# A change to a kernel

A Trainium2 kernel in Tile. Each change is traced through the code before it is run; then its result is given, and at the end why.

## The inputs

From the reference program:

~~~python
kernel_name = 'mk_adj_resnorm_d4_adj_512_b3d574'
~~~

The reference program's inputs, by name, type and shape:

~~~text
x: float32 [3327, 512]
adj: int32 [3327, 3327]
L0_gnn_W: float32 [8, 512, 64]
L0_gnn_a: float32 [8, 128]
L1_gnn_W_nb: float32 [512, 512]
L1_gnn_b_nb: float32 [512]
L1_gnn_W_line: float32 [512, 512]
L1_gnn_b_line: float32 [512]
L2_gnn_W: float32 [512, 512]
L2_gnn_a: float32 [1, 8, 128]
L3_gnn_W: float32 [512, 512]
L3_gnn_a: float32 [256, 1]
~~~

## The kernel

This version passes the check below. Parts that the changes do not touch are left out, as marked.

~~~python
from contextlib import ExitStack
import concourse.bass as bass
import concourse.tile as tile
from concourse import mybir
from concourse._compat import with_exitstack
F32 = mybir.dt.float32
F32R = mybir.dt.float32r
BF = mybir.dt.bfloat16
F8 = mybir.dt.float8e4
I32 = mybir.dt.int32
AF = mybir.ActivationFunctionType
ALU = mybir.AluOpType
# ... lines 13 to 15 left out
P = 128
# ... lines 17 to 34 left out
):
    nc = tc.nc
    N, F = x.shape
    NT = (N + P - 1) // P
# ... lines 39 to 41 left out
    NS = F // P
    HALF = NT // 2
    FW = F // 2
    assert F == 512 and NT % 2 == 0 and N < NP and NT < 32
    IW = HALF * P
    NA = (HALF + 1) // 2
    WA, WB = NA * P, IW - NA * P
    CUTS = ((0, WA // 2), (WA // 2, WA), (WA, WA + WB // 2), (WA + WB // 2, IW))
    assert WA // 2 <= 512
    PIECES = (0, 48, 72, 32)
    EARLY = 10
    QUADS = [(s, min(4, HALF - s)) for s in range(0, HALF, 4)]
# ... lines 54 to 56 left out
    qp = ctx.enter_context(tc.tile_pool(name="q", bufs=2, space=PSUM))
    ident = const.tile([P, P], F32, name="ident")
# ... lines 59 to 76 left out
    eps = const.tile([P, 1], F32, name="eps")
# ... lines 78 to 83 left out
    c1w = const.tile([P, 2, 2, 4], F32, name="c1w")
# ... lines 85 to 94 left out
    rec = const.tile([P, NT, 8], F32, name="rec")
# ... lines 96 to 101 left out
    mask_at = []
# ... lines 103 to 125 left out
        mv = pool.tile([P, 4, 2], F32, name="mv")
        rs = pool.tile([P, 4, 2], F32, name="rs")
# ... lines 128 to 140 left out
        H, D = layer.H, layer.D
        ys, xs, steps = [], [], []
        def load():
            for t in range(t0, t0 + n):
                xr = xpool.tile([P, F], F32, name="xr", tag="hb") if xpool else \
                    pool.tile([P, F], F32, name="xr", bufs=xbufs)
# ... lines 147 to 151 left out
        def divide(s):
            h = ys[s]
            ins = nc.vector.tensor_tensor(h.rearrange("p (h d) -> p h d", h=H), h.rearrange("p (h d) -> p h d", h=H),
                                          rec[:, t0 + s, :H].rearrange("p (h e) -> p h e", e=1).to_broadcast([P, H, D]),
                                          op=ALU.mult)
            if pinned and t0 > 2:
                tc.keep_in_program_order(ins)
            if layer.elu:
                e = pool.tile([P, F], F32, name="e", bufs=ebufs)
                ins = nc.scalar.activation(e, h, AF.Exp)
                if pinned and layer.li == 2 and (t0, s) == (2, 0):
                    tc.keep_in_program_order(ins)
                xs.append(e)
# ... lines 165 to 180 left out
        ys, steps = finish_steps(*a)
# ... lines 182 to 184 left out
    class Layer:
# ... lines 186 to 196 left out
            self.rc = pool.tile([P, NT, H], F32, name="rc")
            self.qc = pool.tile([P, NT, H], F32, name="qc")
            self.sc = pool.tile([P, NT, H], F32, name="sc")
            self.bi = pool.tile([P, NT, H], F32, name="bi")
        def piece_columns(self, pool):
            HS = self.HS
            self.sden = pool.tile([P, NT, 88 * HS], BF, name="sden")
            nc.gpsimd.memset(self.sden, 0.0)
            self.sm = pool.tile([P, NT, 32 * HS], BF, name="sm")
# ... lines 206 to 211 left out
                pt = ps.tile([P, FC, P], F32, name="pt")
# ... lines 213 to 217 left out
        def project2(self, pool, bank, wsb, xT, t):
            H, D = self.H, self.D
# ... lines 220 to 235 left out
        def mean(self, pool, bank, wsb):
# ... lines 237 to 239 left out
            for e in range(2):
                pm = bank(e)
                for c in range(FC):
                    nc.tensor.matmul(pm[:, :FW], xm[:, c:c + 1].to_broadcast([P, P]), wsb[:, c, e, :FW],
                                     start=c == 0, stop=c == FC - 1)
                nc.scalar.mul(ms[:, e * FW:(e + 1) * FW], pm[:, :FW], 1.0 / N)
            nc.sync.dma_start(out=self.vd[NP - 1:NP, :], in_=ms[0:1, :])
# ... lines 247 to 253 stand in the diff
            def clamp():
                ins = nc.vector.tensor_scalar(rc, rc, RCLAMP, -RCLAMP, op0=ALU.min, op1=ALU.max)
                if pinned:
                    tc.keep_in_program_order(ins)
                nc.scalar.activation(rc, rc, AF.Exp, scale=ALPHA - 1.0)
            def quad(s0, n):
                t0 = half * HALF + s0
                pr = qp.tile([P, 4 * P], F32, name="pr", tag="q")
                for s in range(n):
                    nc.tensor.transpose(pr[:H, s * P:(s + 1) * P], self.rc[:, t0 + s, :], ident)
                rr = pool.tile([H, 4 * P], F32, name="rr", tag=tag, bufs=bufs)
                nc.scalar.copy(rr[:, :n * P], pr[:H, :n * P])
                nc.sync.dma_start(out=self.rd[:, t0 * P:(t0 + n) * P], in_=rr[:, :n * P])
            def scales():
                nc.scalar.activation(qc, qc, AF.Exp, scale=1.0 - ALPHA)
                nc.vector.tensor_scalar(sc.bitcast(I32), qc.bitcast(I32), 0x7F800000, None,
                                        op0=ALU.bitwise_and)
# ... lines 271 to 304 stand in the diff
            return [r_]
        def wide_rows(self, ring, u):
            r_ = ring.pop(0)
            ring.append(r_)
            r_ = r_[0].tile([P, 2, IW], F32, name=r_[1])
            if u.wide:
                nc.gpsimd.dma_start(out=r_.rearrange("p k i -> p (k i)"), in_=self.rd[u.h:u.h + 1, :].to_broadcast([P, NP]))
            else:
                for k in range(2):
# ... lines 314 to 319 stand in the diff
            i0 = half * IW
            heads = list(range(s * HS, (s + 1) * HS))
            rb, self.first_rows = self.first_rows or self.rows(rp, half, s), None
            started, self.started = self.started, {}
            po = [po_p.tile([P, 512], F32, name=f"po{c}") for c in range(4)]
            if s == 0:
                self.pd = [po_p.tile([P, 512], F32, name=f"pd{c}") for c in range(2)]
                self.seen = set()
            pd, seen = self.pd, self.seen
            def den(j0, ys):
                def go(c, j, k, e, lhsT, rhs, w_, last):
                    kk = 2 * e + (k if HS == 2 else j % 2)
# ... lines 332 to 339 left out
                if s == (j0 // 2 % NS if HS == 2 else 0):
                    for j, c, k, e in order:
                        a_, w_ = part(c, e)
                        go(c, j0 + j, k, e, self.sm[:, j0 + j, 32 * k:32 * k + 32],
                           mask_at[0](j0 + j, i0 + a_, w_), w_, False)
                o = PIECES[s] - 8 * s
                for j, c, k, e in order:
                    a_, w_ = part(c, e)
# ... lines 348 to 371 stand in the diff
                    for k in range(HS):
                        nc.tensor.matmul(po[c][k * D:(k + 1) * D, :z - a_], vj[:, j % 2, k * D:(k + 1) * D],
                                         ts[k][:, a_:z], start=j == 0, stop=j == NT - 1)
                late.append(ys)
                if j % 4 == 0 and j > 0:
                    for j_ in (j - 4, j - 2):
                        den(j_, [late.pop(0), late.pop(0)])
                if background:
                    background.pop(0)()
                if aside:
                    aside.pop(0)()
            if ending:
# ... lines 384 to 390 stand in the diff
            by_dma = HS == 1 and not final
            for c, (a_, z) in enumerate(CUTS):
                if by_dma:
                    nc.vector.transpose(ob[:, a_:z], po[c][:, :z - a_])
                elif c or HS == 2:
                    nc.scalar.copy(ob[:, a_:z], po[c][:, :z - a_])
                else:
                    nc.vector.tensor_copy(ob[:, a_:z], po[c][:, :z - a_])
            start(1)
            t0 = half * HALF
            def transposed(s0, n):
                pt = qp.tile([P, 4, P], F32, name="pt", tag="q")
                for q in range(n):
                    nc.tensor.transpose(pt[:, q, :], ob[:, (s0 + q) * P:(s0 + q + 1) * P], ident)
                if final:
                    return final(s, s0, n, pt)
                if HS == 2 and half == 1 and s == NS - 1 and n < 4:
                    hb = vp.tile([P, n, P], F32, name="hb", tag="vj")
                elif HS == 2 and half == 1 and s == NS - 1 and s0 >= 8:
                    hb = sp.tile([P, 4, P], F32, name="hb", tag="db", bufs=1)
                else:
                    hb = sp.tile([P, 4, P], F32, name="hb")
                nc.scalar.copy(hb[:, :n], pt[:, :n])
                nc.sync.dma_start(out=hd[(t0 + s0) * P:(t0 + s0 + n) * P, s * P:(s + 1) * P]
                                  .rearrange("(t p) f -> p t f", p=P), in_=hb[:, :n])
# ... lines 416 to 431 left out
            db = sp.tile([P, WA], F32, name="db", bufs=1)
# ... lines 433 to 451 left out
                def place(eng=nc.gpsimd):
                    pes = yp.tile([P, HALF, 2, 2, NS], F32, name="pes", tag="y")
                    held.append(pes)
                    for kk in range(4):
                        q0, nq = (0, NA) if kk < 2 else (NA, HALF - NA)
                        src = dd[32 * kk:32 * kk + 32, :4 * nq].rearrange("i (q m) x -> m i q x", m=4)
                        for m in range(4):
                            ins = eng.dma_start(out=pes[32 * m:32 * m + 32, q0:q0 + nq, kk % 2]
                                                .rearrange("p q o s -> p q (o s)"), in_=src[m])
                            if end and kk + m == 0:
                                tc.keep_in_program_order(ins)
# ... lines 463 to 487 left out
            def sums():
                pe = po[0][:, :2 * HALF * H].rearrange("p (q o h) -> p q o h", q=HALF, o=2) if final else \
                    qp.tile([P, HALF, 2, H], F32, name="pe", tag="q")
                held.append(pe)
                for q in range(HALF):
                    e = int(q >= NA)
                    cc = c1[:, :, 8 * e:8 * e + 8] if HS == 2 else c1w[:, :, e, :]
                    nc.tensor.matmul(pe[:, q, :, :], db[:, (q - e * NA) * P:(q - e * NA + 1) * P], cc,
                                     start=True, stop=True)
            def reciprocals():
                pv = held[0].rearrange("p t o (k s) -> p t o k s", k=HS)
                for k in range(HS):
                    ins = nc.vector.tensor_tensor(r_[:, :, k, ss], pv[:, :, 0, k, ss], rc[:, :, k, ss], op=ALU.mult)
                    if HS == 2:
# ... lines 502 to 518 stand in the diff
                    tc.tile_pool(name="at_s", bufs=2, reuse_waits="tile") as sp, \
                    tc.tile_pool(name="at_po", bufs=1, space=PSUM, reuse_waits="tile") as po_p:
                pools = (tp, yp, vp, rp, sp, po_p)
                jobs = []
                aside = list(aside)
                self.started = {}
                units = [(half, s) for half in range(2) for s in range(NS)] + [None]
                for n, (half, s) in enumerate(units[:-1]):
                    if extra:
# ... lines 528 to 535 stand in the diff
                    f()
    class Unit:
        def __init__(self, group, pos, of, half=None, head=None):
            self.group, self.pos, self.of = group, pos, of
            self.wide, self.half, self.h = half is None, half, head
            self.slot = head // 2
            self.parity = head % 2
            self.first, self.last = pos == 0, pos == of - 1
# ... lines 544 to 552 left out
    def unit8(self, pools, n, ring, background, aside, ending=None):
        tp, yp, vp, sp, po_p = pools
        u = UNITS[n]
        D = self.D
        rb, self.first_rows = self.first_rows or self.wide_rows(ring, u), None
        po = [po_p.tile([P, 512], F32, name=f"po{c}") for c in range(4)]
# ... lines 559 to 564 left out
        pd, seen = self.pd, self.seen
        f0 = u.h * D
        FV = D if u.wide else 2 * D
# ... lines 568 to 586 left out
        def weights(j, t, y, k):
            if u.wide:
                h, to, yo, ro, m = u.h, *(a.rearrange("p k i -> p (k i)") for a in (t, y, rb)), mask_at[0](j, 0, NP)
            else:
                h, to, yo, ro, m = u.h + k, t[:, k, :], y[:, k, :], rb[:, k, :], mask_at[0](j, u.base(k), IW)
            nc.vector.scalar_tensor_tensor(to, ro, self.qc[:, j, h:h + 1], m, op0=ALU.max, op1=ALU.mult)
            nc.scalar.activation(yo, to, AF.Sigmoid, bias=self.bi[:, j, h:h + 1],
                                 scale=self.sc[:, j, h:h + 1], saturate=False)
        made = {}
        late = []
        for j in range(NT):
            if j % 2 == 0:
                vj = vp.tile([P, 2, FV], F32, name="vj")
# ... lines 600 to 623 left out
        ob = sp.tile([P, IW], F32, name="ob", bufs=1)
        for c, (a_, z) in enumerate(CUTS):
            nc.scalar.copy(ob[:, a_:z], po[c][:, :z - a_])
        def transposed(s0, n_):
            pt = qp.tile([P, 4, P], F32, name="pt", tag="q")
            for q in range(n_):
                nc.tensor.transpose(pt[:, q, :], ob[:, (s0 + q) * P:(s0 + q + 1) * P], ident)
            if end and n_ < 4:
                hb = vp.tile([P, n_, P], F32, name="hb", tag="vj")
            elif end and s0 >= 8:
                hb = sp.tile([P, 4, P], F32, name="hb", tag="db", bufs=1)
            else:
                hb = sp.tile([P, 4, P], F32, name="hb")
            nc.scalar.copy(hb[:, :n_], pt[:, :n_])
            for k in range(2 if u.wide else 1):
                w_ = D if u.wide else 2 * D
                r0 = u.base(k) + s0 * P
                nc.sync.dma_start(out=hd[r0:r0 + n_ * P, f0:f0 + w_].rearrange("(t p) f -> p t f", p=P),
                                  in_=hb[:, :n_, k * w_:(k + 1) * w_])
        nothing = lambda: None
        jobs = [nothing, nothing]
        for s0, n_ in QUADS:
# ... lines 646 to 648 left out
        slots = slice(1, NS) if u.wide else slice(0, 1)
# ... lines 650 to 652 left out
        db = sp.tile([P, WA], F32, name="db", bufs=1)
# ... lines 654 to 659 left out
            def sums():
                pe = qp.tile([P, HALF, 2, 2 * NS], F32, name="pe", tag="q")
                held.append(pe)
                for q in range(HALF):
                    e = int(q >= NA)
                    nb = WB // 2 // P
                    x_ = q * P if not e else (q - NA) // nb * (WA // 2) + (q - NA) % nb * P
                    nc.tensor.matmul(pe[:, q, :, :], db[:, x_:x_ + P], c1[:, :, 8 * e:8 * e + 8], start=True, stop=True)
# ... lines 668 to 702 left out
        held = []
        def place(pool):
            pes = pool.tile([P, HALF, 2, 2, NS], F32, name="pes", tag="pes", bufs=1)
            held.append(pes)
            for kk in range(4):
                q0, nq = (0, NA) if kk < 2 else (NA, HALF - NA)
                src = dd[32 * kk:32 * kk + 32, :4 * nq].rearrange("i (q m) x -> m i q x", m=4)
                for m in range(4):
                    ins = nc.sync.dma_start(out=pes[32 * m:32 * m + 32, q0:q0 + nq, kk % 2]
                                            .rearrange("p q o s -> p q (o s)"), in_=src[m])
                    if kk + m == 0:
                        tc.keep_in_program_order(ins)
# ... lines 715 to 727 left out
        self.late = [place, lambda pool: finish_sums()]
        return jobs
    def attention8(self, ring, extra, aside, ending):
        with tc.tile_pool(name="at_t", bufs=3, reuse_waits="tile") as tp, \
                tc.tile_pool(name="at_y", bufs=3, reuse_waits="tile") as yp, \
                tc.tile_pool(name="at_v", bufs=3, reuse_waits="tile") as vp, \
                tc.tile_pool(name="at_s", bufs=2, reuse_waits="tile") as sp, \
                tc.tile_pool(name="at_po", bufs=1, space=PSUM, reuse_waits="tile") as po_p:
# ... lines 736 to 747 left out
        i0 = q * QW
# ... lines 749 to 755 left out
        i0 = q * QW
# ... lines 757 to 761 left out
    def mask_steps(pool, pieces, lag, on_act, pinned, ahead=0):
        held = []
        def step(k):
            if k < len(pieces):
                held.append(mask_load(pool, *pieces[k], nc.scalar if k < ahead else nc.sync))
            if k >= lag:
                ins = mask_set(held[k - lag], *pieces[k - lag], on_act=(k - lag) in on_act)
                if pinned:
                    tc.keep_in_program_order(ins)
                held[k - lag] = None
        return [lambda k=k: step(k) for k in range(len(pieces) + lag)]
    def count_jobs(pool, half):
        jobs = []
        for s0, n in QUADS:
# ... lines 776 to 784 left out
            def none(i0=i0, w_=w_, held=held):
                ct = pool.tile([P, 4 * P], BF, name="ct", tag="hb")
                nc.scalar.copy(ct[:, :w_], held["p"][:, :w_])
                pn = qp.tile([P, 4 * P], F32, name="pn", tag="q")
                nc.tensor.matmul(pn[:, :w_], below, ct[:, :w_], start=True, stop=True)
                nc.vector.tensor_scalar(ct[:, :w_], pn[:, :w_], 128.0, None, op0=ALU.min)
                nc.sync.dma_start(out=ctd[:, i0:i0 + w_], in_=ct[:NT + 1, :w_])
                nb = pool.tile([P, 4 * P], F8, name="nb", tag="hb")
                nc.vector.tensor_scalar(nb[:, :w_], ct[:, :w_], 0.0, None, op0=ALU.is_equal, saturate=False)
                nc.sync.dma_start(out=mask0[P - 1:P, NT - 1, i0:i0 + w_], in_=nb[NT:NT + 1, :w_])
# ... lines 795 to 801 stand in the diff
        def start(self):
            self.early = self.pools.enter_context(tc.tile_pool(name="mk_a", bufs=1, side="right", reuse_waits="tile"))
            self.tiles = {j: self.early.tile([P, NP], F8, name=f"mk{j}") for j in range(self.FIRST)}
        def rest(self):
            pool = self.pools.enter_context(tc.tile_pool(name="mk_b", bufs=1, reuse_waits="tile"))
            for j in range(self.FIRST, NT):
                self.tiles[j] = pool.tile([P, NP], F8, name=f"mk{j}")
        def load(self, j, half, eng=nc.sync):
            hs = slice(half * IW, (half + 1) * IW)
            ins = eng.dma_start(out=self.tiles[j][:, hs], in_=md[j * P:(j + 1) * P, hs])
# ... lines 812 to 815 left out
    mask_tiles = MaskTiles()
    def sage(first, first_pool, xin, prev, nxt, wsrc, dst, ring):
# ... lines 818 to 821 left out
        RING, AHEAD, FIRST = 16, 8, 8
        with tc.tile_pool(name="sg_z", bufs=1, reuse_waits="tile") as zp, \
                tc.tile_pool(name="sg_k", bufs=1, reuse_waits="tile") as kpa, \
                tc.tile_pool(name="sg_m", bufs=2, reuse_waits="tile") as mbp, \
                tc.tile_pool(name="sg_c", bufs=3, reuse_waits="tile") as cyp:
# ... lines 827 to 874 left out
            with tc.tile_pool(name="sa_w", bufs=1, reuse_waits="tile") as wp, \
                    tc.tile_pool(name="sa", bufs=2, reuse_waits="tile") as fp, \
                    tc.tile_pool(name="sa_t", bufs=2, reuse_waits="tile") as sp, \
# ... lines 878 to 883 left out
                    pt = ps.tile([P, FC, P], F32, name="pt")
# ... lines 885 to 915 left out
                        pt = ps.tile([P, FC, P], F32, name="pt")
# ... lines 917 to 945 left out
            with tc.tile_pool(name="sb_w", bufs=1, reuse_waits="tile") as wp, \
                    tc.tile_pool(name="sb_k", bufs=1, reuse_waits="tile") as kpb, \
                    tc.tile_pool(name="sb", bufs=1, reuse_waits="tile") as sp, \
                    tc.tile_pool(name="sb_ps", bufs=1, space=PSUM, reuse_waits="tile") as ps, \
                    tc.tile_pool(name="sb_pk", bufs=1, space=PSUM, reuse_waits="tile") as pkp:
# ... lines 951 to 978 left out
                for b in range(len(blocks)):
                    t0, i0 = blocks[b]
                    for s in range(G):
# ... lines 982 to 993 left out
                        if t0 + s == 0:
                            tc.keep_in_program_order(nc.vector.tensor_copy(
                                wsb[:, :, :, FW:], wa[nxt.li].rearrange("p c (e h) -> p c e h", e=2)))
                        y = output(acc, t0 + s)
                        held = {}
                        def job1(y=y, t=t0 + s, held=held):
                            held["xT"] = nxt.project1(sp, ps, y, t, t < NT - 2)
                        def job2(t=t0 + s, held=held):
# ... lines 1002 to 1007 stand in the diff
                            mask_tiles.load(j, 0, nc.gpsimd)
                        nxt.first_rows = nxt.wide_rows(ring, UNITS[0])
                while jobs:
                    jobs.pop(0)()
                nxt.mean(sp, bank, wsb)
    def third(first):
        with tc.tile_pool(name="col3", bufs=1) as cp:
            rp = mask_tiles.early.tile([P, 2, IW], F32, name="rba")
            L3.columns(cp)
            L3.more_columns(cp)
            sums = ExitStack()
            L3.piece_columns(sums.enter_context(tc.tile_pool(name="more3", bufs=1, side="right")))
            with tc.tile_pool(name="p_w", bufs=1, reuse_waits="tile") as wp, \
                    tc.tile_pool(name="p", bufs=3, reuse_waits="tile") as pp, \
                    tc.tile_pool(name="p_f", bufs=2, reuse_waits="tile") as fp, \
                    tc.tile_pool(name="p_ps", bufs=2, space=PSUM, reuse_waits="tile") as ps:
# ... lines 1024 to 1038 left out
                for t0 in range(0, NT, 2):
                    ys = ahead
# ... lines 1041 to 1043 left out
                    for s, y in enumerate(ys):
                        t = t0 + s
                        store_tile(x3, y, t, nc.sync)
                        xT = L3.project1(pp, ps, y, t)
                        if s == 0 and groups:
                            ahead, steps = groups.pop(0)
                            for f in steps:
                                f()
                        if pend:
                            L3.project2(pp, bank, wsb, *pend)
                        pend = (xT, t)
# ... lines 1055 to 1061 stand in the diff
                L3.project2(pp, bank, wsb, *pend)
                L3.mean(pp, bank, wsb)
            with tc.tile_pool(name="f3", bufs=2) as fp, tc.tile_pool(name="f4", bufs=1) as gp:
                g = gp.tile([P, HALF, F], F32, name="g")
                st = gp.tile([P, HALF, 2, 6], F32, name="st4")
                mv = gp.tile([P, HALF, 2], F32, name="mv4")
                rs = gp.tile([P, HALF, 2], F32, name="rs4")
                FB = F - P
# ... lines 1070 to 1072 left out
                def later(s):
                    jobs = []
                    if s == 0:
                        jobs += [none] * 12
                        for t0 in range(0, HALF, 2):
                            ys, steps = finish_steps(fp, x3, L3, t0, min(2, HALF - t0), 2, together=True)
# ... lines 1079 to 1094 left out
                def first_slots(q0, n):
                    y = g[:, q0:q0 + n, :2 * P]
                    xe = []
                    def divide():
                        xr = fp.tile([P, 2, 2 * P], F32, name="xr")
                        nc.gpsimd.dma_start(out=xr[:, :n], in_=x3[(HALF + q0) * P:(HALF + q0 + n) * P, :2 * P]
                                            .rearrange("(q p) f -> p q f", p=P))
                        for q in range(q0, q0 + n):
                            yq = g[:, q, :2 * P].rearrange("p (h d) -> p h d", d=P)
                            nc.vector.tensor_tensor(yq, yq, rec[:, HALF + q, :2].rearrange("p (h e) -> p h e", e=1)
                                                    .to_broadcast([P, 2, P]), op=ALU.mult)
                        e = fp.tile([P, 2, 2 * P], F32, name="e")
                        nc.scalar.activation(e[:, :n], y, AF.Exp)
                        xe.extend((xr, e))
                    def add():
                        xr, e = xe
                        nc.vector.scalar_tensor_tensor(xr[:, :n], e[:, :n], 1.0, xr[:, :n], op0=ALU.min, op1=ALU.add)
                        nc.vector.scalar_tensor_tensor(y, y, 0.0, xr[:, :n], op0=ALU.max, op1=ALU.add)
                    return [divide, add]
                def final(s, q0, n, pt):
                    qs = slice(q0, q0 + n)
                    if s < 2:
# ... lines 1117 to 1171 stand in the diff
        layer.sm1 = a.rearrange("p c x -> p (c x)")[:, :4 * HALF].rearrange("p (t o k) -> p t o k", o=2, k=2)
    fin0 = ExitStack()
    f0 = fin0.enter_context(tc.tile_pool(name="fin0", bufs=1, side="right"))
    with tc.tile_pool(name="mask0", bufs=1, reuse_waits="tile") as mp0, \
            tc.tile_pool(name="col0", bufs=1) as cp, \
            tc.tile_pool(name="at_r0", bufs=1, reuse_waits="tile") as rp:
        ring = [(rp, "rba")]
        mask0 = mp0.tile([P, NT, NP], F8, name="mask")
# ... lines 1180 to 1183 left out
        with tc.tile_pool(name="p_w", bufs=1, reuse_waits="tile") as wp, \
                tc.tile_pool(name="p", bufs=3, reuse_waits="tile") as pp, \
                tc.tile_pool(name="p_r", bufs=8, reuse_waits="tile") as rw0, \
                tc.tile_pool(name="p_ps", bufs=2, space=PSUM, reuse_waits="tile") as ps:
# ... lines 1188 to 1221 left out
            for t in range(1, NT):
# ... lines 1223 to 1228 left out
                if t == HALF + 1:
                    L0.prepare(pp, 0)
                    L0.cut(pp, 0)
                if t == NT - 6:
                    L0.first_rows = L0.wide_rows(ring, UNITS[0])
            L0.project2(pp, bank, wsb, *pend)
            for f in msteps:
                f()
# ... lines 1237 to 1244 stand in the diff
                jobs = []
                for li, wT, a in ((2, w2T, a2), (3, w3T, a3)):
                    held = {}
                    jobs += [lambda k=k, li=li, wT=wT, a=a, held=held:
                             attend(f0, "h", wa[li], wT, a, k, held) for k in range(FC)]
                return jobs
            if n == 3:
                return [lambda t=t: tc.keep_in_program_order(
# ... lines 1253 to 1255 left out
        rest = ExitStack()
        rawp = rest.enter_context(tc.tile_pool(name="raw", bufs=2))
        ring.insert(0, (rest.enter_context(tc.tile_pool(name="at_s0", bufs=1, reuse_waits="tile")), "rbb"))
# ... lines 1259 to 1263 left out
        attention8(L0, ring, first_jobs, [lambda n=n: some(n) for n in range(len(msteps) * 3 // 4 + 1)],
                     ending=lambda sp: ends.extend(finish(f0, x, L0, 0, 2, 2, nc.sync, None, sp)))
        rest.close()
    with tc.tile_pool(name="col2", bufs=1) as cp:
# ... lines 1268 to 1271 left out
        with tc.tile_pool(name="fin2", bufs=1, side="right") as f2:
            ends = []
            mask_at[0] = mask_tiles.at
            mask_tiles.rest()
            with tc.tile_pool(name="at_r2", bufs=1, reuse_waits="tile") as rp, \
                    tc.tile_pool(name="more2", bufs=1, reuse_waits="tile") as mp:
                ring.insert(0, (rp, "rbb"))
# ... lines 1279 to 1286 stand in the diff
                        mask_tiles.load(j + mask_tiles.FIRST, 0)
                    mask_tiles.load(j, 1)
                attention8(L2, ring, second_jobs, [lambda j=j: reload(j) for j in range(NT)],
                           ending=lambda sp: ends.extend(finish(f2, x2, L2, 0, 2, 2, nc.sync, None, sp, 1)))
            third(ends)
        mask_tiles.pools.close()
def _layout(inputs):
# ... lines 1294 to 1318 left out
    arrays, args = {}, []
# ... lines 1320 to 1329 left out
~~~

## The check

Each version is built for the chip and then run in the instruction-level simulator with its race detector on. The run must end, and the outputs must be finite and agree with the reference within bounds. A version can fail by a data race, a semaphore race, a deadlock, NaN or inf, wrong values, a read of memory that it has not written, or a refusal by the build. The simulator fills memory that was never written with NaN and refuses most reads of bytes that still belong to an earlier tile. Tile gives a tile its slot at its first write; tiles of one tag take their slots in the order in which the code first writes them, while other ready work may be reordered; a deadlock over slots is found when the kernel is built.

## Change 1, to the kernel above

~~~diff
--- before.py
+++ after.py
@@ -247,7 +247,7 @@
         def prepare(self, *args, **kwargs):
             for f in self.prepare_steps(*args, **kwargs):
                 f()
-        def prepare_steps(self, pool, half, tag="rr", bufs=2, pinned=False):
+        def prepare_steps(self, pool, half, tag="rr", bufs=2, pinned=False, early=False):
             H = self.H
             ts = slice(half * HALF, (half + 1) * HALF)
             rc, qc, sc, bi = (a[:, ts, :] for a in (self.rc, self.qc, self.sc, self.bi))
@@ -271,34 +271,52 @@
                 nc.vector.reciprocal(sc, sc)
                 nc.vector.tensor_scalar(sc, sc, STEP, None, op0=ALU.mult)
                 nc.vector.scalar_tensor_tensor(bi, qc, -1.0, sc, op0=ALU.mult, op1=ALU.mult)
-            return [clamp] + [lambda s0=s0, n=n: quad(s0, n) for s0, n in QUADS] + [scales]
-        def cut(self, pool, half, tag="pc", bufs=1, pinned=False):
-            H = self.H
+            quads = [lambda s0=s0, n=n: quad(s0, n) for s0, n in QUADS]
+            if early:
+                return [lambda: [clamp(), scales()]] + quads
+            return [clamp] + quads + [scales]
+        def cut(self, *args, **kwargs):
+            for f in self.cut_steps(*args, **kwargs):
+                f()
+        def cut_steps(self, pool, half, tag="pc", bufs=1, pinned=False, casts=None):
+            H, HS = self.H, self.HS
             ts = slice(half * HALF, (half + 1) * HALF)
             qc, dc = self.qc[:, ts, :], self.dc[:, ts, :]
-            pc = pool.tile([P, HALF, H, 8], BF, name="pc", tag=tag, bufs=bufs)
-            nc.gpsimd.memset(pc, 0.0)
-            rest = pool.tile([P, HALF, H], F32, name="rest", bufs=1)
-            for c0 in (0, 3):
+            held = []
+            cast = nc.scalar.copy if casts else nc.vector.tensor_copy
+            def chain(c0):
+                if not c0:
+                    pc = pool.tile([P, HALF, H, 8], BF, name="pc", tag=tag, bufs=bufs)
+                    nc.gpsimd.memset(pc, 0.0)
+                    held.extend((pc, pool.tile([P, HALF, H], F32, name="rest", bufs=1)))
+                pc, rest = held
                 if c0:
                     nc.vector.tensor_tensor(dc, dc, qc, op=ALU.mult)
-                ins = nc.vector.tensor_copy(pc[:, :, :, c0], dc)
-                if pinned:
+                ins = cast(pc[:, :, :, c0], dc)
+                if pinned and not casts:
                     tc.keep_in_program_order(ins)
-                nc.vector.tensor_tensor(rest, dc, pc[:, :, :, c0], op=ALU.subtract)
-                nc.vector.tensor_copy(pc[:, :, :, c0 + 1], rest)
+                ins = nc.vector.tensor_tensor(rest, dc, pc[:, :, :, c0], op=ALU.subtract)
+                if pinned and casts:
+                    tc.keep_in_program_order(ins)
+                cast(pc[:, :, :, c0 + 1], rest)
                 nc.vector.tensor_tensor(rest, rest, pc[:, :, :, c0 + 1], op=ALU.subtract)
-                nc.vector.tensor_copy(pc[:, :, :, c0 + 2], rest)
-            HS = self.HS
-            sv = self.sden.rearrange("p t (k x) -> p t k x", k=HS)
-            for s_ in range(NS):
-                o = PIECES[s_]
-                nc.vector.tensor_copy(sv[:, ts, :, o:o + 6], pc[:, :, s_ * HS:(s_ + 1) * HS, :6])
-            for k in range(HS):
-                m = self.sm[:, ts, 32 * k:32 * k + 32].rearrange("p t (s c) -> p t s c", c=8)
-                for c0, f in ((0, -0.5), (3, -1.0)):
-                    nc.vector.tensor_scalar(m[:, :, :, c0:c0 + 3], pc[:, :, k::HS, c0:c0 + 3], f, None,
-                                            op0=ALU.mult)
+                cast(pc[:, :, :, c0 + 2], rest)
+            def place():
+                pc = held[0]
+                sv = self.sden.rearrange("p t (k x) -> p t k x", k=HS)
+                for s_ in range(NS):
+                    o = PIECES[s_]
+                    (nc.vector.tensor_copy if casts is None else nc.scalar.copy)(
+                        sv[:, ts, :, o:o + 6], pc[:, :, s_ * HS:(s_ + 1) * HS, :6])
+                for k in range(HS):
+                    m = self.sm[:, ts, 32 * k:32 * k + 32].rearrange("p t (s c) -> p t s c", c=8)
+                    for c0, f in ((0, -0.5), (3, -1.0)):
+                        if casts is None:
+                            nc.vector.tensor_scalar(m[:, :, :, c0:c0 + 3], pc[:, :, k::HS, c0:c0 + 3], f, None,
+                                                    op0=ALU.mult)
+                        else:
+                            nc.scalar.mul(m[:, :, :, c0:c0 + 3], pc[:, :, k::HS, c0:c0 + 3], f)
+            return [lambda: chain(0), lambda: chain(3), place]
         def rows(self, rp, half, s):
             r_ = rp[:, s % 2, :]
             nc.gpsimd.dma_start(out=r_, in_=self.rd[s:s + 1, half * IW:(half + 1) * IW].to_broadcast([P, IW]))
@@ -314,6 +332,16 @@
                     nc.gpsimd.dma_start(out=r_[:, k, :], in_=self.rd[2 * u.slot + k:2 * u.slot + k + 1,
                                                                      u.half * IW:(u.half + 1) * IW].to_broadcast([P, IW]))
             return r_
+        def weights(self, tp, yp, j, h, rb, i0, lo=0, w=IW, pinned=False):
+            t = tp.tile([P, IW], F32, name="t")
+            ins = nc.vector.scalar_tensor_tensor(t[:, :w], rb[:, lo:lo + w], self.qc[:, j, h:h + 1],
+                                                 mask_at[0](j, i0 + lo, w), op0=ALU.max, op1=ALU.mult)
+            if pinned:
+                tc.keep_in_program_order(ins)
+            y = yp.tile([P, IW], F8, name="y")
+            nc.scalar.activation(y[:, :w], t[:, :w], AF.Sigmoid, bias=self.bi[:, j, h:h + 1],
+                                 scale=self.sc[:, j, h:h + 1], saturate=False)
+            return t, y
         def unit(self, pools, half, s, background, aside, final=None, ending=None, following=None):
             H, D, HS = self.H, self.D, self.HS
             tp, yp, vp, rp, sp, po_p = pools
@@ -348,24 +376,14 @@
                     go(c, j0 + j, k, e, self.sden[:, j0 + j, 88 * k + o:88 * k + o + 32],
                        ys[j][k][:, a_:a_ + w_], w_,
                        s == NS - 1 or final is not None and s > 0)
-            def weights(j, k, rb=rb, h0=heads[0], i0=i0, pinned=False):
-                h = h0 + k
-                t = tp.tile([P, IW], F32, name="t")
-                ins = nc.vector.scalar_tensor_tensor(t, rb[k], self.qc[:, j, h:h + 1],
-                                                     mask_at[0](j, i0, IW), op0=ALU.max, op1=ALU.mult)
-                if pinned:
-                    tc.keep_in_program_order(ins)
-                y = yp.tile([P, IW], F8, name="y")
-                nc.scalar.activation(y, t, AF.Sigmoid, bias=self.bi[:, j, h:h + 1],
-                                     scale=self.sc[:, j, h:h + 1], saturate=False)
-                return t, y
             late = []
             for j in range(NT):
                 if j % 2 == 0:
                     vj = vp.tile([P, 2, P], F32, name="vj")
                     nc.sync.dma_start(out=vj, in_=self.vd[j * P:(j + 2) * P, s * P:(s + 1) * P]
                                       .rearrange("(t p) f -> p t f", p=P))
-                ts, ys = zip(*([started.pop(j)] if j in started else [weights(j, k) for k in range(HS)]))
+                ts, ys = zip(*([started.pop(j)] if j in started else
+                               [self.weights(tp, yp, j, heads[k], rb[k], i0) for k in range(HS)]))
                 if following and j == HALF:
                     self.first_rows = self.rows(rp, *following)
                 for c, (a_, z) in enumerate(CUTS):
@@ -384,7 +402,8 @@
                 ending(sp)
             def start(j):
                 if following:
-                    self.started[j] = weights(j, 0, self.first_rows, following[1], following[0] * IW, True)
+                    self.started[j] = self.weights(tp, yp, j, following[1], self.first_rows[0], following[0] * IW, 0,
+                                                   WA if following == (1, NS - 1) else IW, True)
             start(0)
             den(NT - 2, late)
             ob = sp.tile([P, IW], F32, name="ob", bufs=1)
@@ -502,17 +521,89 @@
                         tc.keep_in_program_order(ins)
                     nc.vector.tensor_tensor(r_[:, :, k, ss], pv[:, :, 1, k, ss], r_[:, :, k, ss], op=ALU.add)
                 nc.vector.reciprocal(rec[:, t0:t0 + HALF, hs], rec[:, t0:t0 + HALF, hs])
-            if not final:
-                return jobs[:2] + [sums, nothing, reciprocals] + jobs[2:]
-            take = []
-            def step(k):
-                if k < len(QUADS):
-                    take.append(transposed(*QUADS[k]))
-            jobs = [lambda: step(0), lambda: step(1), sums, reciprocals]
-            for k in range(len(QUADS)):
-                jobs += [lambda k=k: take[k](), lambda k=k: step(k + 2)]
+            return jobs[:2] + [sums, nothing, reciprocals] + jobs[2:]
+        def last_unit(self, pools, background, aside, slots):
+            tp, yp, vp, rp, sp, po_p = pools
+            s = NS - 1
+            rb = self.first_rows[0]
+            started, self.started = self.started, {}
+            po = [po_p.tile([P, 512], F32, name=f"po{c}") for c in range(4)]
+            pd, seen = self.pd, self.seen
+            ob = sp.tile([P, IW], F32, name="ob", bufs=1)
+            o = PIECES[s] - 8 * s
+            db = None
+            for e, (lo, w) in enumerate(((0, WA), (WA, WB))):
+                wc, nq = w // 2, w // P
+                def den(j0, ys):
+                    for c in range(2):
+                        for j in (0, 1):
+                            kk = 2 * e + j
+                            assert (kk, c) in seen
+                            nc.tensor.matmul(pd[c][32 * kk:32 * kk + 32, :wc], self.sden[:, j0 + j, o:o + 32],
+                                             ys[j][:, c * wc:(c + 1) * wc], start=False, skip_group_check=True,
+                                             stop=j0 == NT - 2)
+                late = []
+                for j in range(NT):
+                    if j % 2 == 0:
+                        vj = vp.tile([P, 2, P], F32, name="vj")
+                        nc.sync.dma_start(out=vj, in_=self.vd[j * P:(j + 2) * P, s * P:(s + 1) * P]
+                                          .rearrange("(t p) f -> p t f", p=P))
+                    t, y = started.pop(j) if not e and j in started else self.weights(tp, yp, j, s, rb, IW, lo, w)
+                    for c in range(2):
+                        nc.tensor.matmul(po[2 * e + c][:, :wc], vj[:, j % 2, :], t[:, c * wc:(c + 1) * wc],
+                                         start=j == 0, stop=j == NT - 1)
+                    late.append(y)
+                    if j % 4 == 0 and j > 0:
+                        for j_ in (j - 4, j - 2):
+                            den(j_, [late.pop(0), late.pop(0)])
+                    if background:
+                        background.pop(0)()
+                    if aside:
+                        aside.pop(0)()
+                den(NT - 2, late)
+                if db is None:
+                    db = sp.tile([P, WA], F32, name="db", bufs=1)
+                    nc.gpsimd.memset(db[64:, :], 0.0)
+                for c in range(2):
+                    (nc.scalar.copy if c or not e else nc.vector.tensor_copy)(
+                        ob[:, lo + c * wc:lo + (c + 1) * wc], po[2 * e + c][:, :wc])
+                for c in range(2):
+                    (nc.scalar.copy if c else nc.vector.tensor_copy)(
+                        db[64 * e:64 * e + 64, c * wc:(c + 1) * wc], pd[c][64 * e:64 * e + 64, :wc])
+                r_, rc = (a[:, HALF + e * NA:HALF + e * NA + nq, s] for a in (rec, self.rc))
+                pe = po[2 * e][:, :2 * nq * NS].rearrange("p (q o h) -> p q o h", q=nq, o=2)
+                quads = [(q, min(4, e * NA + nq - q)) for q in range(e * NA, e * NA + nq, 4)]
+                def transposed(k):
+                    if k >= len(quads):
+                        return
+                    q0, n = quads[k]
+                    pt = qp.tile([P, 4, P], F32, name="pt", tag="q")
+                    for q in range(n):
+                        nc.tensor.transpose(pt[:, q, :], ob[:, (q0 + q) * P:(q0 + q + 1) * P], ident)
+                    takes.append(slots(q0, n, pt, e))
+                def sums():
+                    for q in range(nq):
+                        nc.tensor.matmul(pe[:, q, :, :], db[:, q * P:(q + 1) * P], c1w[:, :, e, :], start=True, stop=True)
+                def reciprocals():
+                    nc.vector.tensor_tensor(r_, pe[:, :, 0, s], rc, op=ALU.mult)
+                    nc.vector.tensor_tensor(r_, pe[:, :, 1, s], r_, op=ALU.add)
+                    nc.vector.reciprocal(r_, r_)
+                takes = []
+                jobs = [lambda: transposed(0), lambda: transposed(1), sums, reciprocals]
+                for k in range(len(quads)):
+                    jobs += [lambda k=k: takes[k][0](), lambda k=k: transposed(k + 2)]
+                if e == 0:
+                    while background:
+                        background.pop(0)()
+                    while aside:
+                        aside.pop(0)()
+                    jobs = [lambda: None, lambda: transposed(0), lambda: [sums(), transposed(1)], lambda: None, reciprocals,
+                            lambda: [f() for t in takes for f in t[:2]]] + \
+                        [lambda k=k, i=i: takes[k][i]() for k in range(len(quads)) for i in (2, 3)]
+                    background.extend(jobs + [lambda k=k: [f() for f in takes[k][4:]] for k in range(len(quads))])
+                    background.extend(slots(0, nq, None, 2))
             return jobs
-        def attention(self, rp, extra=None, aside=(), later=None, final=None, ending=None):
+        def attention(self, rp, extra=None, aside=(), later=None, final=None, slots=None):
             with tc.tile_pool(name="at_t", bufs=3 * self.HS, reuse_waits="tile") as tp, \
                     tc.tile_pool(name="at_y", bufs=7, reuse_waits="tile") as yp, \
                     tc.tile_pool(name="at_v", bufs=3, reuse_waits="tile") as vp, \
@@ -528,8 +619,10 @@
                         jobs += extra(sp, half, s)
                     if later and half == 1:
                         aside += later(s)
-                    jobs += self.unit(pools, half, s, jobs, aside, final if half else None,
-                                      ending if (half, s) == (1, NS - 1) else None, units[n + 1])
+                    if (half, s) == (1, NS - 1):
+                        jobs += self.last_unit(pools, jobs, aside, slots)
+                        break
+                    jobs += self.unit(pools, half, s, jobs, aside, final if half else None, None, units[n + 1])
                 while jobs:
                     jobs.pop(0)()
                 for f in aside:
@@ -795,7 +888,7 @@
             jobs += [lambda f=counts: f(0, NT), none]
         return jobs
     class MaskTiles:
-        FIRST = 3
+        FIRST = 2
         def __init__(self):
             self.pools = ExitStack()
             self.tiles = {}
@@ -1002,6 +1095,8 @@
                             nxt.project2(sp, bank, wsb, held["xT"], t)
                             if t == HALF - 1:
                                 side.extend(nxt.prepare_steps(sp, 0, "xT", 1))
+                                nxt.first_cut = nxt.cut_steps(mask_tiles.early, 0, "pc", 1, False, False)
+                                side.extend((nxt.first_cut.pop(0), nxt.first_cut.pop(0)))
                         jobs += [job1, job2]
                     if b == len(blocks) - 2:
                         for j in range(mask_tiles.FIRST):
@@ -1055,7 +1150,7 @@
                         if t == HALF + 1:
                             L3.prepare(pp, 0)
                             L3.first_rows = L3.rows(rp, 0, 0)
-                            L3.cut(pp, 0)
+                            L3.cut(pp, 0, "pc", 1, False, True)
                     if t0 == 0:
                         L3.project2(pp, bank, wsb, *pend)
                         pend = None
@@ -1117,55 +1212,67 @@
                         nc.vector.tensor_copy(g[:, qs, s * P:(s + 1) * P], pt[:, :n])
                         return
                     y = g[:, qs, s * P:(s + 1) * P]
-                    held = {}
-                    def divide():
-                        held["h"] = fp.tile([P, 4, P], F32, name="h", bufs=2) if q0 < 8 or s < NS - 1 else \
-                            fp.tile([P, n, P], F32, name=f"h{q0}", bufs=1)
-                        return nc.vector.tensor_tensor(held["h"][:, :n], pt[:, :n], rec[:, HALF + q0:HALF + q0 + n, s:s + 1]
-                                                       .to_broadcast([P, n, P]), op=ALU.mult)
-                    def exp():
-                        held["e"] = fp.tile([P, 4, P], F32, name="e") if q0 < 8 or s < NS - 1 else \
-                            fp.tile([P, n, P], F32, name=f"e{q0}", bufs=1)
-                        return nc.scalar.activation(held["e"][:, :n], held["h"][:, :n], AF.Exp)
-                    def add1():
-                        return nc.vector.scalar_tensor_tensor(y, held["e"][:, :n], 1.0, y, op0=ALU.min, op1=ALU.add)
-                    def add2():
-                        return nc.vector.scalar_tensor_tensor(y, held["h"][:, :n], 0.0, y, op0=ALU.max, op1=ALU.add)
-                    if s == NS - 1:
-                        lasts.append((q0, n, exp, add1, add2))
-                        return lambda: keep(divide())
-                    divide()
-                    exp()
-                    add1()
-                    add2()
-                lasts = []
-                keep = tc.keep_in_program_order
-                L3.attention(rp, lambda pool, half, s: [lambda: L3.prepare(fp, 1, "xr", 2), lambda: L3.cut(fp, 1, "e", 2)]
-                             if (half, s) == (0, 0) else [], later=later, final=final)
-                def scale(q0, n):
-                    qs = slice(q0, q0 + n)
-                    keep(nc.vector.reciprocal(rs[:, qs, 0], rs[:, qs, 0]))
-                    keep(nc.vector.scalar_tensor_tensor(rs[:, qs, 1], mv[:, qs, 0], -1.0, rs[:, qs, 0],
-                                                        op0=ALU.mult, op1=ALU.mult))
-                    for q in range(q0, q0 + n):
+                    h = fp.tile([P, 4, P], F32, name="h", bufs=2)
+                    nc.vector.tensor_tensor(h[:, :n], pt[:, :n], rec[:, HALF + q0:HALF + q0 + n, s:s + 1]
+                                            .to_broadcast([P, n, P]), op=ALU.mult)
+                    e = fp.tile([P, 4, P], F32, name="e")
+                    nc.scalar.activation(e[:, :n], h[:, :n], AF.Exp)
+                    nc.vector.scalar_tensor_tensor(y, e[:, :n], 1.0, y, op0=ALU.min, op1=ALU.add)
+                    nc.vector.scalar_tensor_tensor(y, h[:, :n], 0.0, y, op0=ALU.max, op1=ALU.add)
+                def scale(q0, n, keep, split):
+                    def factors():
+                        qs = slice(q0, q0 + n)
+                        keep(nc.vector.reciprocal(rs[:, qs, 0], rs[:, qs, 0]))
+                        keep(nc.vector.scalar_tensor_tensor(rs[:, qs, 1], mv[:, qs, 0], -1.0, rs[:, qs, 0],
+                                                            op0=ALU.mult, op1=ALU.mult))
+                    def one(q):
                         y = g[:, q, :]
-                        if q % 2 == 1:
+                        if q % 2 == split:
                             keep(nc.scalar.activation(y, y, AF.Identity, bias=rs[:, q, 1:2], scale=rs[:, q, 0:1]))
                         else:
                             keep(nc.vector.tensor_scalar(y, y, rs[:, q, 0:1], rs[:, q, 1:2], op0=ALU.mult, op1=ALU.add))
                         store(y, HALF + q, q)
-                for _, _, exp, _, _ in lasts:
-                    keep(exp())
-                for k, (q0, n, _, add1, add2) in enumerate(lasts):
-                    keep(add1())
-                    keep(add2())
-                    for q in range(q0, q0 + n):
+                    return [factors] + [lambda q=q: one(q) for q in range(q0, q0 + n)]
+                def slots(q0, n, pt, e):
+                    keep = lambda ins: ins
+                    qs = slice(q0, q0 + n)
+                    if e == 2:
+                        return [lambda: nc.scalar.activation(rs[:, qs, 0], mv[:, qs, 1], AF.Sqrt, bias=eps)] + \
+                            scale(q0, n, keep, 1)
+                    y = g[:, qs, (NS - 1) * P:]
+                    h = fp.tile([P, 4, P], F32, name="h", bufs=2)
+                    ex = fp.tile([P, 4, P], F32, name="e")
+                    def divide():
+                        keep(nc.vector.tensor_tensor(h[:, :n], pt[:, :n], rec[:, HALF + q0:HALF + q0 + n, NS - 1:NS]
+                                                     .to_broadcast([P, n, P]), op=ALU.mult))
+                    def exp():
+                        keep(nc.scalar.activation(ex[:, :n], h[:, :n], AF.Exp))
+                    def add1():
+                        keep(nc.vector.scalar_tensor_tensor(y, ex[:, :n], 1.0, y, op0=ALU.min, op1=ALU.add))
+                    def add2():
+                        keep(nc.vector.scalar_tensor_tensor(y, h[:, :n], 0.0, y, op0=ALU.max, op1=ALU.add))
+                    def stats(q):
                         keep(nc.vector.bn_stats(out=st[:, q, 1, :], in_=g[:, q, FB:]))
                         keep(nc.vector.bn_aggr(out=mv[:, q, :], in_=st[:, q, :, :]))
+                    parts = [divide, exp, add1, add2] + [lambda q=q: stats(q) for q in range(q0, q0 + n)]
+                    if e == 1:
+                        lasts.append((q0, n, parts))
+                    return parts
+                lasts = []
+                L3.attention(rp, lambda pool, half, s: [lambda: L3.prepare(fp, 1, "xr", 2), lambda: L3.cut(fp, 1, "e", 2)]
+                             if (half, s) == (0, 0) else [], later=later, final=final, slots=slots)
+                keep = tc.keep_in_program_order
+                for _, _, parts in lasts:
+                    parts[1]()
+                for k, (q0, n, parts) in enumerate(lasts):
+                    for f in parts[2:]:
+                        f()
                     keep(nc.scalar.activation(rs[:, q0:q0 + n, 0], mv[:, q0:q0 + n, 1], AF.Sqrt, bias=eps))
                     if k > 0:
-                        scale(*lasts[k - 1][:2])
-                scale(*lasts[-1][:2])
+                        for f in scale(*lasts[k - 1][:2], keep, 1):
+                            f()
+                for f in scale(*lasts[-1][:2], keep, 1):
+                    f()
                 sums.close()
     L0, L2, L3 = Layer(0, 8, False), Layer(2, 8, True), Layer(3, 4, True)
     for layer, a in ((L0, xsum), (L2, wa[2])):
@@ -1237,8 +1344,8 @@
             L0.mean(pp, bank, wsb)
         def first_jobs(pool, n):
             if n == 0:
-                return [lambda: None] * 2 + [lambda: L0.prepare(f0, 1, "h", 2, True), lambda: L0.cut(f0, 1, "h", 2, True)] + \
-                    count_jobs(pool, 0)
+                parts, cuts = L0.prepare_steps(f0, 1, "h", 2, True, True), L0.cut_steps(f0, 1, "h", 2, True, True)
+                return [lambda: None] * 2 + parts + cuts + count_jobs(pool, 0)
             if n == 1:
                 return count_jobs(pool, 1)
             if n == 2:
@@ -1279,8 +1386,8 @@
                 L2.piece_columns(mp)
                 def second_jobs(pool, n):
                     if n == 0:
-                        return [lambda: L2.cut(mp, 0, "pc", 1, True)] + [lambda: None] * 2 + \
-                            [lambda: L2.prepare(mp, 1, "rr", 1, True), lambda: L2.cut(mp, 1, "pc", 1, True)]
+                        parts, cuts = L2.prepare_steps(mp, 1, "rr", 1, True, True), L2.cut_steps(mask_tiles.early, 1, "pc", 1, True, True)
+                        return [L2.first_cut.pop()] + [lambda: None] * 2 + parts + cuts
                     return []
                 def reload(j):
                     if j + mask_tiles.FIRST < NT:
~~~

### Trace

1. Hunks in order.
- `prepare_steps`: new `early`, which runs `clamp` and `scales` before the quads.
- `cut` becomes `cut_steps` (`chain(0)`, `chain(3)`, `place`). Casts can move to ScalarE. It touches `dc`, `qc`, `pc`, `rest`, `sden`, `sm`.
- `weights` becomes a method with `lo` and `w`. The old local one goes.
- `start(j)` passes `WA` columns when the next unit is `(1, NS - 1)`.
- `last_unit` is new: a loop over `e`, banks `po0..3`, `pd`, tiles `ob`, `db`, tag "q", background jobs.
- `attention`: `slots` replaces `ending`, and the last unit goes to `last_unit`.
- `FIRST` goes from 3 to 2. `first_cut` is queued in sage on `mask_tiles.early`.
- L3 cut gets `casts=True`. `final` loses its last-slot branch. `scale` and `slots` return step lists, and `lasts` collects `(q0, n, parts)`.
- L0 and L2 job lists use the step forms.

2. `early=True`: does `scales` need the quads, or the reverse? `quad` transposes `self.rc`, which `clamp` finishes in place. `scales` changes `qc`, `sc`, `bi` only. The swap leaves every operand the same.

3. `cut_steps`: who supplies `held`? `chain(0)` allocates `pc` and `rest`, memsets `pc`, and extends `held`. `chain(3)` and `place` unpack it later. The first `if not c0` always runs first, since the list is popped from the front. In sage two `pop(0)` calls take the chains, and `L2.first_cut.pop()` takes the remaining `place`. `chain(3)` multiplies `dc` by `qc`, and `qc` is final because the steps from `prepare_steps`, `scales` included, are queued earlier in `side`. `place` writes `self.sden` and `self.sm`, resolved at the call, after `L2.piece_columns(mp)`. The later `pc` of half 1 has the same tag and `bufs=1` in `early`. Its first write follows job 0, the last reader of the first `pc`. No cycle there.

4. Engine legality of the moved casts: `nc.scalar.copy` and `nc.scalar.mul` go SBUF to SBUF with BF output. ScalarE may do both. With `casts=False`, `chain` uses VectorE and `place` uses ScalarE; both are valid.

5. `FIRST = 2`: `reload` loads `j + FIRST` while it is below `NT`, and `rest` allocates from `FIRST`. Both follow the constant, so each tile is loaded. One mask tile less in `early` offsets the small `pc` and `rest`. Totals cannot be formed from the printed lines.

6. Rows and first tiles of the last unit. `rb = self.first_rows[0]` comes from the previous unit at `j == HALF`, through `self.rows(rp, 1, 3)`. The `started` tiles 0 and 1 hold columns 0 to WA. They are popped only when `not e`, and the e=0 reads end at 2 * wc = WA. Nothing unwritten is read.

7. PSUM accumulation. `po[2 * e + c]` starts at j = 0 and stops at NT - 1. One group is open per bank. `pd[c][32 * kk:...]` has `start=False` and quadrants 2e and 2e+1, already in `seen`. Its bits are set by earlier units. The e=0 copy reads quadrants 0 and 1, and Tile serialises same-bank accesses of two engines within one tile. That closes.

8. Now the jobs that e=0 leaves behind. The loop head is
`for e, (lo, w) in enumerate(((0, WA), (WA, WB))):` then `wc, nq = w // 2, w // P`.
Inside the same function body stand
`def sums(): for q in range(nq): nc.tensor.matmul(pe[:, q, :, :], db[...], c1w[:, :, e, :], ...)`
and `takes.append(slots(q0, n, pt, e))` in `transposed`. Neither binds `e` or `nq` as a default. At the end of e=0 the jobs are only put in `background`. They are called by `background.pop(0)()` inside the j loop of e=1. Which `e` do they see?

9. By hand, taking HALF = 11 as an example: NA = 6, WA = 768, WB = 640, NT = 22.
- End of e=0: `pe` is 6 groups of 8 in `po[0]`, `quads` = (0,4), (4,2).
- e=1 head: `e` = 1, `nq` = 5. `pe`, `quads`, `takes`, `r_`, `rc` and the functions keep their e=0 bindings, since those are reassigned only after the j loop.
- j=0: `None`. j=1: `transposed(0)` calls `slots(0, 4, pt, 1)`.
- j=2: `sums()` runs q = 0..4 with `c1w[:, :, 1, :]`.
- j=4: `reciprocals` reads `pe` for all six q.
With any HALF that has background work the value of `e` is 1 here; the sizes only change how many q are missed.

10. What does `sums` then compute? In e=0, `nc.gpsimd.memset(db[64:, :], 0.0)` clears partitions 64 to 127 and `pd` fills 0 to 63. The e=1 copy into `db[64:128]` comes after the j loop. The filling of `c1w` is in omitted lines. But the passing `sums` contracts all 128 partitions of a `db` whose rows 0 to 63 hold e=0 and rows 64 to 127 hold e=1 for the same columns. It gets a right sum only if `c1w[:, :, 1, :]` is zero on rows 0 to 63. So each new product is zero weight times live row, plus live weight times zero row: exactly 0.

11. `reciprocals`: `r_ = pe0 * rc` = 0, `r_ = pe1 + r_` = 0, then `nc.vector.reciprocal(r_, r_)` gives inf for q = 0..4. For q = 5, `pe` holds leftover `po[0]` attention values: finite and wrong. `divide` multiplies `pt` by inf, which is inf or NaN. It flows through `exp`, the adds, `bn_stats` and the stores.

12. Second effect: `slots(..., e)` with e = 1 also appends the e=0 quads to `lasts`, giving four entries. The tail calls `parts[1]` and `parts[2:]` again on tiles `h` and `e` of the first two quads. Tag "h" has `bufs=2`, and the e=1 quads write two more `h`. Does that deadlock? The third `h` must await the last accessor of one of the first two, a late `exp` and `add2`. Those depend on e=0 data, `y` and its store only, and pass through the identity `keep`. No printed dependency leads from them back to the third `h`, so ready work may be moved ahead. A scheduler that will not move that far would report a slot deadlock at build. The printed lines do not force it.

13. Correction to step 8 on reach: `background.extend(slots(0, nq, None, 2))` is evaluated at once in e=0, so it has `nq` = 6 and is correct. Jobs of e=1 itself are returned and run after the loop, with e = 1, and are right. Only the deferred e=0 jobs are wrong.

14. Weighing. The late-bound `e` in `sums` is certain on every schedule and drives zero denominators into a reciprocal, hence inf in `rec` and the outputs. A slot deadlock through the doubled `lasts` entries is possible and would be met earlier, at build. Plain wrong values would need nonzero cross rows in `c1w`, which step 10 argues against. The forecast is a failure by inf or NaN.

Verdict before the run: it produces NaN or inf (chance of passing: 4 in 100).

### Result

The version produced NaN or inf.

~~~text
NonfiniteError: rec_100 has 65536 nonfinite elements, 100%
~~~

## Trying a fix

Steps 8 to 11 found it: deferred `sums` sees `e` 1, and `reciprocals` inverts zeros. 65536 is 128 by 4 by 128: all elements of `divide`'s read of `rec` for the first quad, broadcast to `[P, n, P]` with `n` = 4. Binding `e` and `nq` at definition repairs it, also in `transposed`, step 12's doubled `lasts`.

~~~diff
--- before.py
+++ after.py
@@ -574,5 +574,5 @@
                 pe = po[2 * e][:, :2 * nq * NS].rearrange("p (q o h) -> p q o h", q=nq, o=2)
                 quads = [(q, min(4, e * NA + nq - q)) for q in range(e * NA, e * NA + nq, 4)]
-                def transposed(k):
+                def transposed(k, e=e):
                     if k >= len(quads):
                         return
@@ -582,5 +582,5 @@
                         nc.tensor.transpose(pt[:, q, :], ob[:, (q0 + q) * P:(q0 + q + 1) * P], ident)
                     takes.append(slots(q0, n, pt, e))
-                def sums():
+                def sums(e=e, nq=nq):
                     for q in range(nq):
                         nc.tensor.matmul(pe[:, q, :, :], db[:, q * P:(q + 1) * P], c1w[:, :, e, :], start=True, stop=True)
~~~

The deferred sums now use the live rows of `db` for all first-part groups, and only second-part quads enter `lasts`. The other late names, such as `pe` and `takes`, change only after the second j loop; with the example of 22 tiles, 20 deferred jobs are gone by then. Left are a race or wrong values that the inf hid, since left-out lines feed `jobs` and `c1w`. The printed arithmetic favours a pass. Chance of passing: 85 in 100.

The patched version passed the check.

The run confirms that binding `e` and `nq` at definition clears the nonfinite values; nothing was run on a chip. It tests both bindings together, so the one in `transposed` is not proven alone. The patch cures the fault and gives up no overlap. `pe`, `quads`, `takes`, `r_` and `rc` stay late-bound, safe only while the deferred jobs end before the second j loop does. The count of 20 jobs rests on step 9's example.

## Why change 1 failed

The deciding rule is one of Python, not of the chip: a closure reads a variable of the enclosing function when it is called, while a default argument is fixed when the function is defined. Before the change, `unit` made one set of jobs per call, so each set kept its own bindings. `last_unit` makes two sets in one call. The same wrong instructions would be emitted for a chip, so a chip would be harmed too (not run).

The trace in hindsight. Steps 8 to 11 decided it, and they hold.

The zero cross rows of `c1w` in step 10 rested on left-out lines and an inference from the passing `sums`; the nonfinite result and the passing patched version agree with it. HALF = 11 in step 9 was an example, and the argument does not need it.

Step 12's open doubt is settled for the failing version: it built and ran, so the doubled `lasts` entries caused no slot deadlock. They were still a real second fault, since `exp`, the adds and the statistics of the first-pass quads would run again. In the patched version `slots(q0, n, pt, e)` gets 0 for those quads, so they stay out of `lasts`.

To carry over. When jobs made inside a loop are queued and run during a later trip, list each free name in them and find its value at the call. A mix of rebound loop variables and not yet rebound locals can select the wrong constants over memory that is still zero.
